# A change to a kernel

A Trainium2 kernel in raw Bass. Each change is traced through the code before it is run; then its result is given, and at the end why.

## The inputs

From the reference program:

~~~python
kernel_name = 'mk_recurrent_d2_jaxref_r4_1934f0'
~~~

The reference program's inputs, by name, type and shape:

~~~text
L0_attn_x: float32 [8, 512, 256]
L0_attn_w_qkv: float32 [768, 256]
L0_attn_w_out: float32 [256, 256]
L0_ffn_w_gate: int32 [768, 256]
L0_ffn_w_up: int32 [768, 256]
L0_ffn_w_down: int32 [256, 768]
L1_attn_in_proj_w: float32 [256, 768]
L1_attn_in_proj_b: float32 [768]
L1_attn_short_w: float32 [256, 1, 3]
L1_attn_short_b: float32 [256]
L1_attn_fw1: float32 [1, 64]
L1_attn_fb1: float32 [64]
L1_attn_fw2: float32 [64, 128]
L1_attn_fb2: float32 [128]
L1_attn_fw3: float32 [128, 512]
L1_attn_fb3: float32 [512]
L1_attn_out_w: float32 [256, 256]
L1_attn_out_b: float32 [256]
L1_ffn_wg1: float32 [256, 64]
L1_ffn_bg1: float32 [64]
L1_ffn_wg2: float32 [64, 40]
L1_ffn_bg2: float32 [40]
L1_ffn_We: float32 [20, 256, 256]
L1_ffn_be: float32 [20, 256]
~~~

## The kernel

This version passes the check below. Parts that the changes do not touch are left out, as marked.

~~~python
import math
import numpy as np
import concourse.bass as bass
from concourse import mybir
from contextlib import ExitStack
F32 = mybir.dt.float32
F32R = mybir.dt.float32r
F16 = mybir.dt.float16
I32 = mybir.dt.int32
U32 = mybir.dt.uint32
ALU = mybir.AluOpType
ACT = mybir.ActivationFunctionType
AX = mybir.AxisListType
P = 128
B, T, C = 8, 512, 256
# ... lines 16 to 44 left out
def program(nc, x, wqkvT, woutT, wguT, wdT, wg1, bg1, wg2, bg2, winT, bin_, short, wo2, bo2, fw1, fb1, fw2, fb2,
# ... lines 46 to 52 left out
    with ctx:
# ... lines 54 to 88 left out
        before = keep("before", [P, P], F16)
# ... lines 90 to 1056 left out
        with nc.Block() as block:
# ... lines 1058 to 1087 left out
                act.activation(h2s[:, :], PS[:, 5, :], ACT.Gelu, bias=fb2c[:, 0:1]).then_inc(f_sb, 1)
                act.wait_ge(f_cf, 1)
                act.activation(v2[:, HI, :, :], Z[:, 0, :, :], ACT.Copy).then_inc(f_hi, 1)
                act.wait_ge(t_in, 16 * 6)
                for hi, src in ((Inv, st_i), (Win, st_win)):
                    act.activation(hi[:, HI, :, :], src[:, :, :], ACT.Copy).then_inc(t_hi, 1)
                for half in range(2):
                    act.wait_ge(f_ps, 4 + 2 * half)
                    act.activation(HA[:, half, :, :].rearrange("p a c -> p (a c)"), PS[:, 4 + 2 * half, :], ACT.Copy
                                   ).then_inc(h_sb, 1)
                    act.activation(HN[:, half, :, :].rearrange("p a c -> p (a c)"), PS[:, 4 + 2 * half, :], ACT.Copy
                                   ).then_inc(h_sb, 1)
                    act.wait_ge(f_ps, 5 + 2 * half)
                    act.activation(HB[:, half, :, :].rearrange("p a c -> p (a c)"), PS[:, 5 + 2 * half, :], ACT.Copy
                                   ).then_inc(h_sb, 1)
            @block.tensor
            def _(pe):
                pe.wait_ge(m_in, 16 * 8)
                pe.matmul(PS[0:64, 4, :], fw1s[:, :], posr[:, :], start=True, stop=True).then_inc(f_ps, 1)
                pe.wait_ge(f_sb, 1)
                pe.matmul(PS[:, 5, :], fw2s[:, :], h1s[:, :], start=True, stop=True).then_inc(f_ps, 1)
                pe.wait_ge(f_sb, 2)
                for t in range(NT):
                    last = pe.matmul(PS[:, 6 + t // 2, C * (t % 2):C * (t % 2) + C], h2s[:, P * t:P * t + P], fw3s[:, :],
                                     start=True, stop=True)
                last.then_inc(f_ps, 1)
                pe.wait_ge(f_lo, 1)
                transform(pe, v2, 4, f_ps)
                pe.wait_ge(r_pool, 1)
                pe.wait_ge(r_dve, PLAN_STEPS)
                for n in range(2):
                    last = pe.matmul(PS[:, 2, 128 * n:128 * n + NBLK], ones[:, :], spread[:, n, :], start=True, stop=True)
                last.then_inc(r_ps, 1)
            @block.vector
            def _(dve):
                made = [0]
                def step(ins):
                    made[0] += 1
                    ins.then_inc(r_dve, 1)
                    dve.wait_ge(r_dve, made[0])
                for part in range(2):
                    ranks(dve, B - 1, 0, part)
                dve.tensor_copy(last_row[:, :], next_row[:, :])
                step(dve.tensor_tensor(per[:, 3, :], next_row[:, :], first_row[:, :], ALU.subtract))
                step(dve.tensor_scalar(peri[:, 0, :], per[:, 3, :], float(P - 1), None, ALU.add))
                step(dve.tensor_scalar(peri[:, 1, :], peri[:, 0, :], 7, None, ALU.arith_shift_right))
                step(dve.tensor_copy(per[:, 0, :], peri[:, 1, :]))
                step(dve.tensor_copy(per[:, 1, :], per[:, 0, :]))
                a, z = 1, 2
                for d in (1, 2, 4, 8, 16):
                    dve.tensor_copy(per[:, z, 0:d], per[:, a, 0:d])
                    step(dve.tensor_tensor(per[:, z, d:NE], per[:, a, d:NE], per[:, a, 0:NE - d], ALU.add))
                    a, z = z, a
                step(dve.tensor_scalar(per[:, 4, :], per[:, a, :], tile_col[:, 0:1], None, ALU.is_le))
                step(dve.tensor_tensor(per[:, 5, :], per[:, 4, :], per[:, 0, :], ALU.mult))
                step(dve.tensor_reduce(out=col[:, 0:1], in_=per[:, 4, :], op=ALU.add, axis=AX.X))
                step(dve.tensor_reduce(out=col[:, 1:2], in_=per[:, 5, :], op=ALU.add, axis=AX.X))
                step(dve.tensor_tensor(col[:, 1:2], tile_col[:, 0:1], col[:, 1:2], ALU.subtract))
                step(dve.tensor_scalar(col[:, 1:2], col[:, 1:2], float(P), None, ALU.mult))
                step(dve.scalar_tensor_tensor(out=col[:, 1:2], in0=col[:, 0:1], scalar=float(CAP), in1=col[:, 1:2],
                                              op0=ALU.mult, op1=ALU.add))
                step(dve.tensor_tensor(per[:, 6, :], per[:, a, :], per[:, 0, :], ALU.subtract))
                step(dve.scalar_tensor_tensor(out=shift[:, :], in0=per[:, 6, :], scalar=-float(P), in1=first_row[:, :],
                                              op0=ALU.mult, op1=ALU.add))
                for n in range(2):
                    step(dve.tensor_scalar(spread[:, n, :], ident[:, 0:NBLK], col[:, n:n + 1], None, ALU.mult))
                assert made[0] == PLAN_STEPS
                dve.wait_ge(f_ps, 3)
                for n in range(2):
                    last = dve.tensor_tensor(Z[:, 0, 2 * n:2 * n + 2, :], PS[:, 6 + n, :].rearrange("p (t c) -> p t c", t=2),
                                             fb3b[:, :].unsqueeze(1).to_broadcast([P, 2, C]), ALU.add)
                last.then_inc(f_cf, 1)
                dve.wait_ge(t_hi, 1)
                dve.tensor_tensor(Fwd[:, LO, :, :], st_f[:, :, :], f(Fwd[:, HI, :, :]), ALU.subtract)
                dve.wait_ge(f_hi, 1)
                dve.tensor_tensor(v2[:, LO, :, :], Z[:, 0, :, :], f(v2[:, HI, :, :]), ALU.subtract).then_inc(f_lo, 1)
                dve.wait_ge(h_sb, 6)
                step(dve.tensor_copy(HN[0:1, :, 0, :], HB[0:1, :, 0, :]))
                dve.memset(HB[0:1, :, 0, :], 0.0)
                dve.wait_ge(r_ps, 1)
# ... lines 1168 to 1174 stand in the diff
            n, last = len(PAIRS) * chunks, None
            for c in range(chunks):
                for i, j in PAIRS:
                    n -= 1
                    last = pe.matmul(out, lhs(i, c), rhs(j, c), start=last is None, stop=stop and n == 0,
                                     skip_group_check=not stop)
            return last
        def project(pe, b):
            pe.wait_ge(U["xT_in"], 16 * (b + 1))
            at_least(pe, U["vf_sb"], 4 * b)
            for m in range(4):
                products(pe, PS[:, m, :], lambda i, c: Win[:, i, c, P * m:P * m + P],
                         lambda j, c: xT[:, j, c, :], CC).then_inc(U["vx_ps"], 1)
        def transposes(pe, b):
            pe.wait_ge(U["conv"], 4 * (b + 1))
            if b > 0:
                at_least(pe, U["s_sb"], 2 * (b - 1))
            for t in range(NT):
                for m in range(CC):
                    o = C * (t % 2) + P * m
                    last = pe.transpose(PS[:, 4 + t // 2, o:o + P], cv[:, 0, m, P * t:P * t + P], ident[:, :])
            last.then_inc(U["tr"], 1)
        def forward(pe, b):
            pe.wait_ge(U["v2_lo"], b + 1)
            pe.wait_ge(U["vx_sb"], 4 * (b + 1))
            transform(pe, v2, 0, U["vf_ps"])
        def back_whole(pe, b):
            pe.wait_ge(U["z_lo"], 2 * b + 1)
            at_least(pe, U["o_sb"], 2 * b)
            for m in range(CC):
                products(pe, PS[:, 6 + m, :], lambda i, c: Zs[:, i, 0, c, P * m:P * m + P],
                         lambda j, c: Inv[:, j, c, :], NQ, stop=False)
        def back_mixed(pe, b):
            pe.wait_ge(U["z_lo"], 2 * (b + 1))
            for m in range(CC):
                n = 0
                for c in range(NQ):
                    for i, j in PAIRS:
                        n += 1
                        last = pe.matmul(PS[:, 6 + m, T // 2:T], Zs[:, i, 1, c, P * m:P * m + P],
                                         Inv[:, j, c, 0:T // 2], start=False, stop=n == 3 * NQ,
                                         skip_group_check=True)
                last.then_inc(U["y_ps"], 1)
        def project_out(pe, b, last):
            pe.wait_ge(U["o_sb"], 2 * (b + 1))
            pe.wait_ge(U["v2_lo"], B if last else b + 2)
            if last:
                pe.wait_ge(U["s_sb"], 2 * b)
            for t in range(NT):
                for c in range(CC):
                    ins = pe.matmul(PS[:, 4 + t // 2, C * (t % 2):C * (t % 2) + C],
                                    o32[:, c, P * t:P * t + P], Wo2[:, c, :], start=c == 0, stop=c == CC - 1)
                if t % 2:
                    ins.then_inc(U["s_ps"], 1)
        def projected(act, b, tiles):
            for m in tiles:
                act.wait_ge(U["vx_ps"], 4 * b + m + 1)
                if m < 2:
                    at_least(act, U["conv"], 4 * b)
                dst = vt[:, m, 1:T + 1] if m < 2 else x2_of(b, m - 2)
                act.activation(dst, PS[:, m, :], ACT.Identity, bias=binc[:, m:m + 1]).then_inc(U["vx_sb"], 1)
        def first_tap(act, b):
            for m in range(CC):
                act.wait_ge(U["vx_sb"], 4 * b + m + 1)
                if m == 0:
                    at_least(act, U["tr"], b)
                    if b > MID:
                        act.wait_ge(U["edges"], 1)
                act.activation(cv[:, 0, m, :], vt[:, m, 0:T], ACT.Identity, scale=shortc[:, m, 0:1],
                               bias=shortc[:, m, 3:4]).then_inc(U["conv0"], 1)
        def split_v_high(act, b):
            act.wait_ge(U["tr"], b + 1)
            at_least(act, U["vf_ps"], 4 * b)
            act.activation(v2[:, HI, :, :].rearrange("p (a t) c -> p a (t c)", a=2), PS[:, 4:6, :], ACT.Copy
                           ).then_inc(U["v2_hi"], 1)
        def transformed(act, b):
            for n in range(4):
                act.wait_ge(U["vf_ps"], 4 * b + n + 1)
                if n == 0:
                    at_least(act, U["dstep"], ND * b)
# ... lines 1255 to 1263 left out
        def short_filter(dve, b):
            for k in (1, 2):
                for m in range(CC):
# ... lines 1267 to 1271 left out
                    if k == 2:
                        dve.wait_ge(U["vx_sb"], 4 * b + 2)
                        if b > MID:
# ... lines 1275 to 1391 left out
        with nc.Block() as block:
            @block.sync
            def _(sp):
# ... lines 1395 to 1401 left out
                sp.wait_ge(U["dstep"], ND * MID)
                for u in range(RING):
                    load_block(sp, u)
                sp.wait_ge(U["conv"], 4 * (MID + 1))
                sp.wait_ge(U["tr"], MID + 1)
                sp.dma_start(bes[:, :], be.partition_broadcast(P)).then_inc(b_in, 16)
            @block.tensor
            def _(pe):
# ... lines 1410 to 1412 left out
                for b in range(MID):
                    pe_turn(pe, b)
            @block.scalar
            def _(act):
# ... lines 1417 to 1422 left out
                for b in range(MID):
# ... lines 1424 to 1433 left out
            def _(dve):
# ... lines 1435 to 1437 left out
                for b in range(MID):
# ... lines 1439 to 1445 left out
                branch_out(dve, MID - 1)
# ... lines 1447 to 1456 left out
            before()
            for i in range(NI):
                turn(i, last=i == NI - 1)
        with nc.Block() as block:
            @block.sync
            def _(sp):
                def turn(i, last=False):
                    for u in range(RING):
                        if not last:
                            sp.wait_ge(W["tr"], RING * i + u + 1)
                            load_block(sp, RING * (i + 1) + u)
                        if u % HALF == HALF - 1:
                            h_ = u // HALF
                            sp.wait_ge(W["kept"], RING * i + u + 1)
                            sp.dma_start(half_rows(slots_out, 2 * i + h_), yb[:, HALF * h_:HALF * h_ + HALF, :]
                                         ).then_inc(yb_out[h_], 16)
                in_turns(sp, lambda: None, turn)
                for h_ in range(2):
                    sp.wait_ge(yb_out[h_], 16 * NI)
            @block.tensor
            def _(pe):
                def transposes(i, u):
                    if u % HALF == 0:
                        pe.wait_ge(xb_in[u // HALF % 2], 16 * HALF * (i + u // RING + 1))
                    at_least(pe, W["xT"], RING * i + u - HALF + 1)
                    for c in range(CC):
                        last = pe.transpose(PS[:, u % HALF, P * c:P * c + P], xb[:, u % RING, P * c:P * c + P],
                                            ident[:, :])
                    last.then_inc(W["tr"], 1)
                def expert_of(block):
                    return pe.value_load(block_expert[0:1, bass.ds(block, 1)], min_val=0, max_val=NE - 1)
                def turn(i, last=False):
                    nonlocal expert
                    for u in range(RING):
                        if not last or u + 2 < RING:
                            transposes(i, u + 2)
                        pe.wait_ge(W["xT"], RING * i + u + 1)
                        at_least(pe, W["kept"], RING * i + u - HALF + 1)
                        for c in range(CC):
                            ins = pe.matmul(PS[:, HALF + u % HALF, 0:C], xbT[:, u, c, :],
                                            Wes[:, bass.ds(expert, 1), c, :].rearrange("p o n -> p (o n)"),
                                            start=c == 0, stop=c == CC - 1)
                            if c == 0 and not (last and u + 1 == RING):
                                following = expert_of(RING * i + u + 1)
                        ins.then_inc(W["out"], 1)
                        expert = following
                def before():
                    transposes(0, 0)
                    transposes(0, 1)
                    pe.wait_ge(w_e, 16 * CC * NE // 4)
                expert = expert_of(0)
                in_turns(pe, before, turn)
            @block.scalar
            def _(act):
                def turn(i, last=False):
                    for u in range(RING):
                        act.wait_ge(W["tr"], RING * i + u + 1)
                        at_least(act, W["out"], RING * (i - 1) + u + 1)
                        act.activation(xbT[:, u, :, :].rearrange("p c k -> p (c k)"), PS[:, u % HALF, 0:C],
                                       ACT.Copy).then_inc(W["xT"], 1)
                in_turns(act, lambda: None, turn)
            @block.vector
            def _(dve):
                def turn(i, last=False):
                    for u in range(RING):
                        expert = dve.value_load(block_expert[0:1, bass.ds(RING * i + u, 1)], min_val=0, max_val=NE - 1)
                        dve.wait_ge(W["out"], RING * i + u + 1)
                        if u % HALF == 0:
                            at_least(dve, yb_out[u // HALF], 16 * i)
                        dve.tensor_tensor(yb[:, u, :], PS[:, HALF + u % HALF, 0:C], bes[:, bass.ds(expert * C, C)],
                                          ALU.add).then_inc(W["kept"], 1)
                def before():
                    dve.wait_ge(b_in, 16)
                in_turns(dve, before, turn)
        cursor[0] = wes_at
        yg = keep("yg", [P, 2, TOPK, NT, C])
        acc = keep("acc", [P, 2, NT, C])
        sg = keep("sg", [P, 2, NT, C])
        x1b = keep("x1b", [P, 2, NT, C])
        assert cursor[0] <= nc.sbuf_usable_end
        X = {n: sem("x_" + n) for n in "idle prem acc_sb sg_sb prod out_sb".split()}
        for n in ("x1_in", "got", "stored"):
            X[n] = [sem(f"x_{n}{e}") for e in range(2)]
        combined = {b: [b - 1] + ([B - 1] if b == B - 1 else []) for b in range(MID, B)}
        def load_x1(sp, n):
            sp.dma_start(x1b[:, n % 2, :, :], x1_rows[n].rearrange("(t p) d -> p t d", p=P)
                         ).then_inc(X["x1_in"][n % 2], 16)
        def gate(n, t, k):
            return gates[:, NT * n + t, k:k + 1]
        def first_choice(act, n):
            act.wait_ge(X["got"][n % 2], 128 * (n // 2 + 1))
            at_least(act, X["out_sb"], n - 1)
            for t in range(NT):
                last = act.activation(acc[:, n % 2, t, :], yg[:, n % 2, 0, t, :], ACT.Identity, scale=gate(n, t, 0))
            last.then_inc(X["prem"], 1)
        def silu_of_mixture(act, n):
            act.wait_ge(X["acc_sb"], n + 1)
            at_least(act, X["stored"][n % 2], 16 * (n // 2))
            act.activation(sg[:, n % 2, :, :], acc[:, n % 2, :, :], ACT.Silu).then_inc(X["sg_sb"], 1)
        def second_choice(dve, n):
            dve.wait_ge(X["prem"], n + 1)
            dve.wait_ge(X["got"][n % 2], 128 * (n // 2 + 1))
            for t in range(NT):
                last = dve.scalar_tensor_tensor(out=acc[:, n % 2, t, :], in0=yg[:, n % 2, 1, t, :],
                                                scalar=gate(n, t, 1), in1=acc[:, n % 2, t, :],
                                                op0=ALU.mult, op1=ALU.add)
            last.then_inc(X["acc_sb"], 1)
        def result_rows(dve, n):
            dve.wait_ge(X["sg_sb"], n + 1)
            dve.wait_ge(U["s_sb"], 2 * (n + 1))
            dve.tensor_tensor(acc[:, n % 2, :, :], sg[:, n % 2, :, :], s2[:, NT * n:NT * n + NT, :], ALU.mult
                              ).then_inc(X["prod"], 1)
            dve.wait_ge(X["prod"], n + 1)
            dve.wait_ge(X["x1_in"][n % 2], 16 * (n // 2 + 1))
            dve.tensor_tensor(sg[:, n % 2, :, :], acc[:, n % 2, :, :], x1b[:, n % 2, :, :], ALU.add
                              ).then_inc(X["out_sb"], 1)
        with nc.Block() as block:
            @block.sync
            def _(sp):
                load_x1(sp, 0)
                load_x1(sp, 1)
                for n in range(B):
                    sp.wait_ge(X["out_sb"], n + 1)
                    sp.dma_start(out[n].rearrange("(t p) d -> p t d", p=P), sg[:, n % 2, :, :]
                                 ).then_inc(X["stored"][n % 2], 16)
                    if n + 2 < B:
                        load_x1(sp, n + 2)
                for e in range(2):
                    sp.wait_ge(X["stored"][e], 16 * B // 2)
            @block.tensor
            def _(pe):
                for b in range(MID, B):
                    pe_turn(pe, b)
            @block.scalar
            def _(act):
                for b in range(MID, B):
                    last = b == B - 1
                    split_z_high(act, b, 0)
                    for n in combined[b][0:1]:
                        first_choice(act, n)
                    if not last:
                        projected(act, b + 1, (0, 1))
                        first_tap(act, b + 1)
                        projected(act, b + 1, (2,))
                    split_z_high(act, b, 1)
                    for n in combined[b][0:1]:
                        silu_of_mixture(act, n)
                    for n in combined[b][1:2]:
                        first_choice(act, n)
                    if not last:
                        projected(act, b + 1, (3,))
                        if b + 2 < B:
                            next_rows_T(act, b + 2)
                        split_v_high(act, b + 1)
                    for n in combined[b][1:2]:
                        silu_of_mixture(act, n)
                    if not last:
                        transformed(act, b + 1)
            @block.vector
            def _(dve):
                for b in range(MID, B):
                    last = b == B - 1
                    with_filter(dve, b)
                    for n in combined[b][0:1]:
                        second_choice(dve, n)
                    if b > MID:
                        branch_out(dve, b - 1)
# ... lines 1624 to 1626 left out
                    for n in combined[b][0:1]:
# ... lines 1628 to 1630 left out
                    for n in combined[b][1:2]:
# ... lines 1632 to 1635 left out
                    for n in combined[b][1:2]:
# ... lines 1637 to 1698 left out
~~~

## The check

Each version is built for the chip and then run in the instruction-level simulator with its race detector on. The run must end, and the outputs must be finite and agree with the reference within bounds. A version can fail by a data race, a semaphore race, a deadlock, NaN or inf, wrong values, a read of memory that it has not written, or a refusal by the build. The simulator fills memory that was never written with NaN and refuses most reads of bytes that still belong to an earlier tile. The race detector takes semaphore waits and drains, with what follows from them, as order. Queue order serves between TensorE's matmuls and transposes, except in the row-tile case below; on another engine it does not order a compute instruction's write after an earlier compute instruction's read, whatever the distance. It also counts as data races, when nothing orders them, two engines on one PSUM bank and 32-partition quadrant, reads included; two matmuls from different row tiles of one tiling mode into one bank and quadrant; and two Pool instructions in which different Q7 cores both read or both write the same 16 partitions, the cores being counted from each operand's start partition. A wait on an engine's compute instruction covers its earlier compute instructions. Most reads of SBUF or PSUM bytes last written under another tensor's name are refused, padding included.

## Change 1, to the kernel above

~~~diff
--- before.py
+++ after.py
@@ -1168,7 +1168,7 @@
                 dve.tensor_scalar(block_expert[:, :], PS[:, 2, 0:NBLK], float(NE - 1), None, ALU.min)
                 dve.tensor_copy(block_row[:, :], PS[:, 2, 128:128 + NBLK])
         ND = 20
-        MID = 1
+        MID = 2
         def x2_of(b, m):
             return s2[:, NT * b + 2 * m:NT * b + 2 * m + 2, :].rearrange("p t c -> p (t c)")
         def products(pe, out, lhs, rhs, chunks, stop=True):
~~~

### Trace

1. There is one hunk: `MID = 1` becomes `MID = 2`. It moves the boundary between the batches handled in the Block that ends with `branch_out(dve, MID - 1)` and those handled in the last Block. It reaches the trip counts `range(MID)` and `range(MID, B)`, the sync waits on `U["dstep"]`, `U["conv"]` and `U["tr"]`, the guards `b > MID` on `U["edges"]`, and the table `combined`. Semaphores of the last part raised through `combined`: `X["prem"]`, `X["acc_sb"]`, `X["sg_sb"]`, `X["prod"]`, `X["out_sb"]`. No shape, bank or tensor size changes.

2. First Block. Do the sync waits still have enough increments? `sp.wait_ge(U["dstep"], ND * MID)` moves from 20 to 40, `U["conv"]` from 8 to 12, and `U["tr"]` from 2 to 3. The loops over `range(MID)` now run b = 0 and b = 1. If each trip prepares batch b + 1, as the last Block's printed act turn does, batch 2 is prepared and conv reaches 12 and tr reaches 3. The bodies at lines 1417 to 1445 are left out, so that part stays unconfirmed. The thresholds at least scale with MID.

3. Does `branch_out` still cover batch 0? The printed calls are `branch_out(dve, MID - 1)`, now batch 1, and in the last Block `if b > MID: branch_out(dve, b - 1)`, now batches 2 to 6 at b = 3 to 7. Batch 0 would need a call inside the left-out loop body. It cannot be settled from printed lines, and the verdict need not rest on it.

4. Space: `keep` sizes such as `yg`, `acc`, `sg` and `x1b` do not contain MID. `x2_of` still indexes `s2` by b alone. Nothing grows in the printed code, so a refusal over space has no basis.

5. The table: `combined = {b: [b - 1] + ([B - 1] if b == B - 1 else []) for b in range(MID, B)}`. Before, the keys were 1 to 7 and the n values were 0, 1, 2, 3, 4, 5, then 6 and 7, all eight batches. Now the keys are 2 to 7: `combined[2] = [1]`, `combined[3] = [2]`, a middle entry `combined[5] = [4]`, and `combined[7] = [6, 7]`. The batches handled are 1 to 7. Does anything else combine batch 0? The printed scalar loop calls `first_choice` only for entries of `combined`, and the vector loop calls `second_choice` likewise. Batch 0 is dropped.

6. Do the waits count batches from the first one handled, or by absolute n? In the scalar turn b = 2, `first_choice(act, 1)` waits on `X["got"][1]` at 128 and on `X["out_sb"]` at 0. Its `last.then_inc(X["prem"], 1)` brings prem to 1.

7. In the vector turn b = 2, `second_choice(dve, 1)` begins with `dve.wait_ge(X["prem"], n + 1)`, which is prem >= 2. Prem stands at 1. The next increment is `first_choice(act, 2)`, in scalar turn b = 3.

8. Can the scalar queue get to turn 3? After `split_z_high(act, 2, 1)` it meets `silu_of_mixture(act, 1)`, whose first line is `act.wait_ge(X["acc_sb"], n + 1)`, or acc_sb >= 2. The printed increment of acc_sb is the end of `second_choice`, which has not run even once. Acc_sb is 0. Scalar waits for Vector and Vector waits for Scalar, so the cycle is closed whatever the timing.

9. Could an unseen line add the missing count? In the old version prem received one increment per batch in order 0 to 7 and each wait was exactly n + 1. The printed producer accounts for every count needed, and nothing printed supplies an extra.

10. The sync queue is stuck as well: `sp.wait_ge(X["out_sb"], n + 1)` with n = 0 needs one `result_rows`. The vector engine never reaches it. Even if it did, the first product would be for batch 1 while the store writes `out[0]`.

11. Could a race appear sooner? The MoE Block's `block_expert`, `xbT` and `yb` turns do not use MID. PSUM use per batch keeps its waits by absolute b. No printed pair of accesses loses its order, though the hidden turn bodies leave some room.

12. Ranking: the cycle of step 8 is certain on every schedule. The missing batch 0 would give wrong output only if the run ended, which it cannot. The forecast is a hang in the last Block, with Vector at prem >= 2 and Scalar heading for acc_sb >= 2.

Verdict before the run: it deadlocks (chance of passing: 2 in 100).

### Result

The version deadlocked.

~~~text
DeadlockException: Deadlock detected!
simulate(): machine quiescent with 7 timeline(s) still parked — deadlock:
  Core 0: ACT waits for DVE, DVE waits for ACT.
  The program has branches, so an instruction said to be still to come may never run.
  Core 0: ACT is stuck at I-11912 (Activation, kernel.py:1555): x_acc_sb (Sem217) is 0 and must be >= 2. DVE I-12162 (TensorScalarPtr, kernel.py:1560) would add 1, but comes 4 instructions after I-12158, where DVE is stuck; 6 more instructions would add to it.
  Core 0: DVE is stuck at I-12158 (EventSemaphore, just before kernel.py:1560): x_prem (Sem216) is 1 and must be >= 2. ACT I-11936 (Activation, kernel.py:1550) would add 1, but comes 16 instructions after I-11912, where ACT is stuck; 5 more instructions would add to it.
  Core 0: SP is stuck at I-11063 (DMACopy, kernel.py:1580): x_out_sb (Sem220) is 0 and must be >= 1. DVE I-12184 (TensorTensor, kernel.py:1571) would add 1, but comes 17 instructions after I-12158, where DVE is stuck; 6 more instructions would add to it.
  Core 0: PL is stuck at I-12614 (EventSemaphore, just before kernel.py:1645): x_acc_sb (Sem217) is 0 and must be >= 1. DVE I-12162 (TensorScalarPtr, kernel.py:1560) would add 1, but comes 4 instructions after I-12158, where DVE is stuck; 6 more instructions would add to it.
  Core 0: PE is stuck at I-11141 (EventSemaphore, just before kernel.py:1195): u_conv (Sem180) is 12 and must be >= 16. DVE I-12165 (TensorScalarPtr, kernel.py:1276) would add 1, but comes 6 instructions after I-12158, where DVE is stuck; 19 more instructions would add to it.
~~~

## Trying a fix

Steps 5 to 8 found this fault. The message has DVE at x_prem 1 of 2 and ACT, line 1555, at x_acc_sb 0 of 2: both counts lack batch 0, which `combined` drops at `MID = 2`. The repair puts 0 before 1 in `combined[MID]`.

~~~diff
--- before.py
+++ after.py
@@ -1538,5 +1538,5 @@
         for n in ("x1_in", "got", "stored"):
             X[n] = [sem(f"x_{n}{e}") for e in range(2)]
-        combined = {b: [b - 1] + ([B - 1] if b == B - 1 else []) for b in range(MID, B)}
+        combined = {b: list(range(b - 1 if b > MID else 0, b)) + ([B - 1] if b == B - 1 else []) for b in range(MID, B)}
         def load_x1(sp, n):
             sp.dma_start(x1b[:, n % 2, :, :], x1_rows[n].rearrange("(t p) d -> p t d", p=P)
~~~

`combined[2]` becomes `[0, 1]`, which the slices `[0:1]` and `[1:2]` take in order, so every absolute count again starts at batch 0. Both `yg` and `acc` slots are distinct for 0 and 1. The new risk is a second entry in a turn that also prepares batch 3: its left-out vector lines likely keep the scalar order, but a cyclic wait there is possible. A fault hidden by the deadlock also remains possible. Chance of passing: 86 in 100.

The patched version passed the check.

The run confirms that the one-line patch removes the cyclic wait; the patched version was not run on a chip. It cures the fault and keeps `MID = 2`, with no wait added. It gives up spacing: turn 2 combines batches 0 and 1. The forecast's vector order rests on left-out lines, which the pass does not show. A `MID` of 3 would list three batches, and the slices `[0:1]` and `[1:2]` would skip the third.

## Why change 1 failed

The rule is that a wait for at least `n + 1` on a semaphore raised once per handled batch passes only after n + 1 batches have been handled, so it stands for batch n when the batches are handled in order from 0. It follows from the code. With `MID = 1` the table started at batch 0, and that protected these waits. A chip would hang too: the Trainium skill's page "Debugging Trainium Hangs" names an unsatisfiable set of semaphore waits as a usual cause.

The trace in hindsight. The forecast was right, and steps 5 to 8 decided it. The message settles step 2's doubt for the first Block: conv is at 12, and SP is stuck at the later wait on `X["out_sb"]`, past its wait for tr at 3. Its "5 more instructions would add to it" for prem also fits step 5: batches 1 to 7 give seven increments, one done, one named, five more. Step 3 rested on left-out lines, and the deadlock did not show whether `branch_out` covers batch 0. For batch 0, `result_rows` waits for `U["s_sb"]` >= 2 before it multiplies by that batch's part of `s2`, and the patched version passed with the left-out loop body as it was, so that body likely covers it. The wrong output weighed in steps 10 and 12 was never reached.

To carry over. When a constant that splits a loop over batches between blocks is moved, list which batches each derived table still names, and compare every wait written as `n + 1` with the count of increments made before it on the first trip.
